# A change to a kernel

A Trainium2 kernel in raw Bass. Each change is traced through the code before it is run; then its result is given, and at the end why.

## The inputs

The reference program's inputs, by name, type and shape:

~~~text
L0_attn_x: float32 [4, 1024, 128]
L0_attn_Wz0: float32 [128, 128]
L0_attn_bz0: float32 [128]
L0_attn_Wh0: float32 [128, 128]
L0_attn_bh0: float32 [128]
L0_attn_Wz1: float32 [128, 128]
L0_attn_bz1: float32 [128]
L0_attn_Wh1: float32 [128, 128]
L0_attn_bh1: float32 [128]
L0_ffn_slot_init: float32 [64, 128]
L0_ffn_w1: float32 [256, 64]
L0_ffn_b1: float32 [64]
L0_ffn_w2: float32 [64, 64]
L0_ffn_b2: float32 [64]
L0_ffn_tau: float32 [1]
L0_ffn_Wih: float32 [384, 128]
L0_ffn_Whh: float32 [384, 128]
L0_ffn_bih: float32 [384]
L0_ffn_bhh: float32 [384]
L0_ffn_wq: float32 [128, 32]
L0_ffn_bq: float32 [32]
L0_ffn_wk: float32 [128, 32]
L0_ffn_bk: float32 [32]
L0_ffn_wv: float32 [128, 128]
L0_ffn_bv: float32 [128]
L0_ffn_ln_g: float32 [128]
L0_ffn_ln_b: float32 [128]
L0_ffn_wvp: float32 [128, 128]
L0_ffn_bvp: float32 [128]
L0_ffn_wo: float32 [128, 128]
L0_ffn_bo: float32 [128]
L1_attn_Wq: float32 [128, 128]
L1_attn_bq: float32 [128]
L1_attn_Wk: float32 [128, 128]
L1_attn_bk: float32 [128]
L1_attn_Wv: float32 [128, 128]
L1_attn_bv: float32 [128]
L1_attn_Wo: float32 [128, 128]
L1_attn_bo: float32 [128]
L1_attn_sample_idx: int32 [35]
L1_ffn_gate_w: float32 [2, 128]
L1_ffn_w1: float32 [2, 128, 512]
L1_ffn_b1: float32 [2, 512]
L1_ffn_w2: float32 [2, 512, 128]
L1_ffn_b2: float32 [2, 128]
L1_ffn_sw1: float32 [128, 512]
L1_ffn_sb1: float32 [512]
L1_ffn_sw2: float32 [512, 128]
L1_ffn_sb2: float32 [128]
L2_attn_Wq: float32 [128, 1024]
L2_attn_bq: float32 [1024]
L2_attn_Wk: float32 [128, 1024]
L2_attn_bk: float32 [1024]
L2_attn_Wv: float32 [128, 1024]
L2_attn_bv: float32 [1024]
L2_attn_Wo: float32 [1024, 128]
L2_attn_bo: float32 [128]
L2_ffn_router_w: float32 [8, 128]
L2_ffn_w13: float32 [8, 128, 512]
L2_ffn_w2: float32 [8, 256, 128]
L3_attn_norm_w: float32 [128]
L3_attn_skip_w: float32 [256, 128]
L3_attn_in_w: float32 [256, 128]
L3_attn_conv_w: float32 [256, 1, 4]
L3_attn_conv_b: float32 [256]
L3_attn_wd1: float32 [64, 256]
L3_attn_wd2: float32 [256, 64]
L3_attn_wd2_b: float32 [256]
L3_attn_wb: float32 [16, 256]
L3_attn_wc: float32 [16, 256]
L3_attn_A_log: float32 [256, 16]
L3_attn_W_D: float32 [256]
L3_attn_out_w: float32 [128, 256]
L3_ffn_Wr: float32 [128, 8]
L3_ffn_br: float32 [8]
L3_ffn_W1: float32 [8, 128, 512]
L3_ffn_b1: float32 [8, 512]
L3_ffn_W2: float32 [8, 512, 128]
L3_ffn_b2: float32 [8, 128]
~~~

## The kernel

This version passes the check below. Parts that the changes do not touch are left out, as marked.

~~~python
import numpy as np
import concourse.bass as bass
from concourse import mybir
from contextlib import ExitStack
F32 = mybir.dt.float32
FR = mybir.dt.float32r
I32 = mybir.dt.int32
ALU = mybir.AluOpType
ACT = mybir.ActivationFunctionType
AX = mybir.AxisListType.X
FILL = -3.0e38
NB, L, D = 4, 1024, 128
T = NB * L
NT = T // 128
CH = 512
NCH = T // CH
# ... lines 17 to 38 left out
LAST = 8
def place():
    off, at, spans = 0, {}, []
    for k, g in enumerate(GROUPS):
# ... lines 43 to 65 left out
class Sig:
    def __init__(self, lent, keys):
        self.sem, first = lent
        self.keys, self.n = list(keys), 0
        self.place = {k: first + j + 1 for j, k in enumerate(self.keys)}
# ... lines 71 to 76 left out
    def at(self, key):
        return self.sem, self.place[key]
class Eng:
    def __init__(self, eng):
        self.eng, self.passed = eng, {}
    def wait_ge(self, sem, n):
        if n > self.passed.get(id(sem), 0):
            self.eng.wait_ge(sem, n)
            self.passed[id(sem)] = n
class Arena:
    def __init__(self, mem, memr, size, at=0):
# ... lines 88 to 97 left out
def ch(ap, i, k=CH):
    return ap[:, i * k:(i + 1) * k]
def tile(ap, i):
    return ap[:, i * 128:(i + 1) * 128]
def turns(takers, n):
    takers = list(takers)
    return {t: (j % n, takers[j - n] if j >= n else None) for j, t in enumerate(takers)}
# ... lines 105 to 108 left out
def build(nc, wp, xT_d, sidx_d, cs_d, vecs_d, out_d):
    at, spans, WN = place()
# ... lines 111 to 125 left out
    for name, n in (("W", WN), ("XT", T), ("XK", T), ("SM", SMN), ("TMP", TN)):
        mem[name] = nc.alloc_sbuf_tensor_at(name, [128, n], F32, offset=base)
        if name in ("W", "XK", "TMP"):
# ... lines 129 to 131 left out
    XT, XK, SM = mem["XT"][:, :], mem["XK"][:, :], mem["SM"][:, :]
    PSALL = nc.alloc_psum_tensor("ps", [128, 4096], F32)[:, :]
    PS = [PSALL[:, i * 512:(i + 1) * 512] for i in range(8)]
# ... lines 135 to 138 left out
    arena_xk = lambda: Arena(mem["XK"], mem["XKr"], T)
    arena_w = lambda o, end: Arena(mem["W"], mem["Wr"], end, o)
    def mm(out, lhsT, rhs, start=True, stop=True, **k):
        return nc.tensor.matmul(out, lhsT, rhs, start=start, stop=stop, **k)
# ... lines 143 to 147 left out
    def act(out, x, f, bias=0.0, scale=1.0, acc=None):
        if acc is None:
            return nc.scalar.activation(out, x, f, bias=bias, scale=scale)
        return nc.scalar.activation(out, x, f, bias=bias, scale=scale, accum_out=acc)
# ... lines 152 to 179 left out
    LN_SRC = lambda k: XK if k == 5 else XT
    LN_ROUTE = {5: ("rwT", 3)}
    LN_ALONE = [k for k in (1, 2, 3, 4, 5, 8) if k <= LAST]
    ln_plans = {}
    for k in LN_ALONE:
        p = ln_plans[k] = [("centre", (k, 0)), ("centre", (k, 1))]
        for i in range(NCH):
            if i + 2 < NCH:
                p.append(("centre", (k, i + 2)))
            p.append(("norm", (k, i)))
            if k == 8:
                continue
            if i > 0:
                p.append(("back", (k, i - 1)))
            if k in LN_ROUTE and i > 1:
                p.append(("route", (k, i - 2)))
        if k < 8:
            p.append(("back", (k, 7)))
# ... lines 198 to 201 left out
    ln_sq = Sig(sem("ln_squares"), of(ln_all, "norm"))
    ln_sd = Sig(sem("ln_deviation"), of(ln_all, "norm"))
    ln_rs = Sig(sem("ln_reciprocal"), of(ln_all, "norm"))
    ln_xk = Sig(sem("ln_normed"), of(ln_all, "norm"))
    ln_tr = Sig(sem("ln_turned"), of(ln_all, "back"))
    ln_xv = Sig(sem("ln_rows_by_dve"), [(k, i) for k, i in of(ln_all, "back") if k not in LN_ROUTE])
    ln_xa = Sig(sem("ln_rows_by_act"), [(k, i) for k, i in of(ln_all, "back") if k in LN_ROUTE])
    ln_xh = Sig(sem("ln_high_parts"), [(k, i) for k, i in of(ln_all, "back") if k in LN_ROUTE])
    ln_xl = Sig(sem("ln_low_parts"), [(k, i) for k, i in of(ln_all, "back") if k in LN_ROUTE])
    ln_lg = Sig(sem("ln_logits"), of(ln_all, "route"))
    def layernorm(k):
# ... lines 213 to 215 left out
        src, plan = LN_SRC(k), ln_plans[k]
        last, routed = k == 8 or k == LAST, k in LN_ROUTE
        if last:
            plan = [(s, a) for s, a in plan if s in ("centre", "norm")]
        pc, pt = PS[0:4], PS[4:7]
        q4 = lambda ap, i: ap[:, 4 * i:4 * i + 4]
        def pe(e):
            for step, (_, i) in plan:
# ... lines 224 to 229 left out
                elif step == "back":
# ... lines 231 to 233 left out
                    for j in range(4):
                        r = turn(tile(pt[i % 3], j), tile(XK, 4 * i + j), w("ident"))
# ... lines 236 to 243 left out
        def scalar(e):
            e.wait_ge(s_eps, 1)
            for step, (_, i) in plan:
                if step == "norm":
                    e.wait_ge(*ln_cen.at((k, i)))
                    for j in range(4):
                        c = 4 * i + j
                        r = act(tile(junk[i % 2], j), tile(pc[i % 4], j), ACT.Square, scale=128 ** -0.5, acc=ss[:, c:c + 1])
                    r.then_inc(*ln_sq((k, i)))
                    e.wait_ge(*ln_sq.at((k, i)))
                    act(q4(sd, i), q4(ss, i), ACT.Sqrt, bias=eps).then_inc(*ln_sd((k, i)))
                elif step == "back" and routed:
                    e.wait_ge(*ln_tr.at((k, i)))
                    acopy(ch(XT, i), pt[i % 3]).then_inc(*ln_xa((k, i)))
        def dve(e):
            for step, (_, i) in plan:
                if step == "norm":
# ... lines 261 to 263 left out
                    tt(g3(ch(XK, i), 4), g3(pc[i % 4], 4), spread(q4(rs, i), 128), ALU.mult).then_inc(*ln_xk((k, i)))
                elif step == "back" and routed:
# ... lines 266 to 270 left out
                elif step == "back":
                    e.wait_ge(*ln_tr.at((k, i)))
                    copy(ch(XT, i), pt[i % 3]).then_inc(*ln_xv((k, i)))
        def sync(e):
            if last:
                for i in range(NCH):
                    e.wait_ge(*ln_xk.at((k, i)))
                    nc.sync.dma_start(out_d.rearrange("b (n p) d -> p (b n) d", p=128)[:, 4 * i:4 * i + 4, :],
                                      g3(ch(XK, i), 4)).then_inc(s_out, 16)
        return dict(pe=pe, dve=dve, act=scalar, sync=sync)
    def stage1():
# ... lines 282 to 291 left out
        bias = Sig(sem("s1_biases"), ("nb", "bh5"))
# ... lines 293 to 298 left out
        before = lambda p, n: seq[p - n]
        def pe(e):
            e.wait_ge(s_w[0], 16)
            for p, (l, i) in enumerate(seq):
# ... lines 303 to 306 left out
                if p >= 4:
                    e.wait_ge(*sg.at(before(p, 4)))
                    e.wait_ge(*gg.at(before(p, 4)))
# ... lines 310 to 312 left out
        def scalar(e):
            e.wait_ge(s_w[0], 16)
            e.wait_ge(*bias.at("bh5"))
            for p, (l, i) in enumerate(seq):
                pz, ph = PS[2 * (p % 4)], PS[2 * (p % 4) + 1]
                e.wait_ge(*zh.at((l, i)))
                if p >= 3:
                    e.wait_ge(*hs.at(before(p, 3)))
                act(Ba[p % 3], pz, ACT.Sigmoid, bias=nb[:, l:l + 1], scale=-1.0)
                act(Bz[p % 3], pz, ACT.Sigmoid, bias=b[:, 2 * l:2 * l + 1])
                act(Bs[p % 3], ph, ACT.Sigmoid, bias=b[:, 2 * l + 1:2 * l + 2]).then_inc(*sg((l, i)))
        def dve(e):
# ... lines 325 to 327 left out
            ts(nb, b2[:, 0, :], -1.0, None, ALU.mult).then_inc(*bias("nb"))
            ts(bh5, b2[:, 1, :], 0.5, None, ALU.add).then_inc(*bias("bh5"))
            e.wait_ge(*bias.at("bh5"))
            for p, (l, i) in enumerate(seq):
                a, z, s, g = Ba[p % 3], Bz[p % 3], Bs[p % 3], Bg[p % 3]
                e.wait_ge(*sg.at((l, i)))
                if p >= 3:
                    e.wait_ge(*hs.at(before(p, 3)))
# ... lines 336 to 355 left out
    def stage2():
# ... lines 357 to 394 left out
        def pe(e):
# ... lines 396 to 404 left out
            def inputs(b):
                e.wait_ge(*alpha.at(2 * b + 1))
                for c in range(8):
                    r = mm(b64(PS[4], b), tile(XK, b * 8 + c), A3[:, b * 8 + c, :], c == 0, c == 7)
# ... lines 409 to 484 left out
        def scalar(e):
            e.wait_ge(*V.at("b1"))
            for i in range(NCH):
                e.wait_ge(*hid.at(i))
                act(hb[i], ph[i % 4][0:64, :], ACT.Gelu, bias=b1p).then_inc(*gelu(i))
# ... lines 490 to 497 left out
            act(gr, c4(PS[6], 0), ACT.Sigmoid, bias=bsum[:, 0:1]).then_inc(*A("gr"))
            act(gz, c4(PS[6], 1), ACT.Sigmoid, bias=bsum[:, 1:2]).then_inc(*A("gz"))
            alpha_rows(0)
            e.wait_ge(*V.at("tn1"))
            act(gn, tn, ACT.Tanh).then_inc(*A("gn"))
            alpha_rows(1)
            e.wait_ge(*V.at("ssub"))
            act(sc, sc, ACT.Exp, scale=32 ** -0.5).then_inc(*A("sexp"))
# ... lines 506 to 508 left out
            for b in range(NB):
                r = act(tile(jk, b), tile(PS[1][0:64, :], b), ACT.Square, scale=128 ** -0.5, acc=ss[:, b:b + 1])
            r.then_inc(*A("ysq"))
            e.wait_ge(*A.at("ysq"))
            act(sd, ss, ACT.Sqrt, bias=eps[0:64, :]).then_inc(*A("ysd"))
# ... lines 514 to 618 left out
    def stage3():
# ... lines 620 to 661 left out
        def keys_values(b):
            yield [("xk", b)]
            for i in range(2):
                yield [("key", (b, i))]
            yield [("vmean", b)]
            for i in range(2):
                yield [("value", (b, i))]
        def ahead(args, name):
            made = 0
            for k in range(len(args)):
# ... lines 672 to 675 left out
                yield out
        def queries(b):
            hots = ahead([(b, g, c) for g in range(2) for c in range(8)], "hot")
            for g in range(2):
                out = []
                for c in range(8):
                    out += next(hots) + [("gather", (b, g, c))]
                    if c % 2:
                        yield out
                        out = []
                yield [("gathered", (b, g))]
                yield [("qproj", (b, g))]
        def put(b):
            yield [("pos", (b, 0)), ("pos", (b, 1))]
            hots = ahead([(b, i, j) for i in range(2) for j in range(5)], "uhot")
            for i in range(2):
                out = []
                for j in range(5):
                    out += next(hots) + [("put", (b, i, j))]
                    if j % 2:
                        yield out
                        out = []
                yield out + [("placed", (b, i))]
                yield [("oproj", (b, i))]
        def chain(*gens):
            for g in gens:
                yield from g
        plan_b1, plan_b2, plan = [], [], []
# ... lines 704 to 755 left out
        takers = []
        for s, a in whole:
            if s in ("key", "vmean", "value", "qproj", "pos", "oproj") or (s == "gather" and a[2] == 0) or (s == "put" and a[2] == 0):
                takers.append((s, a[0:2] if s in ("gather", "put") else a))
        bank3 = turns(takers, 3)
        let_go = {"key": k_act, "vmean": vm_dve, "value": v_dve, "gather": gx_act, "qproj": qp_sum, "pos": ps_act,
                  "put": pl_act, "oproj": op_dve}
        hot_of = turns(picked(whole, "hot", "uhot"), 4)
        bank = lambda s, a: PS[5 + bank3[s, a][0]]
        def bank_free(e, s, a):
            before = bank3[s, a][1]
            if before is not None:
                e.wait_ge(*let_go[before[0]].at(before[1]))
        def measure_pe(e):
            e.wait_ge(s_w[2], 16)
            e.wait_ge(*V.at("so"))
            for b in range(NB):
                for c in range(8):
                    r = mm(PS[6][:, b * 35:(b + 1) * 35], tile(XK, b * 8 + c), SO[:, c * 35:(c + 1) * 35], c == 0, c == 7)
# ... lines 775 to 797 left out
        def side_pe(e, step, a):
            if step == "key":
# ... lines 800 to 803 left out
                mm(bank(step, a), w("aWk"), ch(XT, 2 * b + i)).then_inc(*k_pe(a))
            elif step == "vmean":
                p = bank(step, a)
# ... lines 807 to 812 left out
            elif step == "value":
                b, i = a
                bank_free(e, step, a)
                for j in range(4):
                    r = mm(tile(bank(step, a), j), tile(XT, b * 8 + 4 * i + j), w("aWv"))
                r.then_inc(*v_pe(a))
            elif step == "gather":
                b, g, c = a
                n = (cuts[g][1] - cuts[g][0]) * 16
                p, oh = bank(step, (b, g)), hotb[hot_of["hot", a][0]][:, 0:n]
# ... lines 823 to 828 left out
            elif step == "qproj":
# ... lines 830 to 833 left out
                mm(bank(step, a)[:, 0:(u1 - u0) * 16], w("aWq"), Xs[:, u0 * 16:u1 * 16]).then_inc(*qp_pe(a))
            elif step == "pos":
                b, i = a
                bank_free(e, step, a)
                mm(bank(step, a)[0:112, :], E64[:, b * 112:(b + 1) * 112], ch(posT, i)).then_inc(*ps_pe(a))
            elif step == "put":
                b, i, j = a
                p, oh = bank(step, (b, i)), hotb[hot_of["uhot", a][0]][0:112, :]
# ... lines 842 to 847 left out
            elif step == "oproj":
                bank_free(e, step, a)
                e.wait_ge(*pl_act.at(a))
                mm(bank(step, a), w("aWo"), otb[a[1]]).then_inc(*op_pe(a))
# ... lines 852 to 897 left out
        def side_act(e, step, a):
            if step == "xk":
                if a:
                    e.wait_ge(*k_low.at((a - 1, 1)))
                act(KTb, ch(XT, a, L), ACT.Copy, scale=1.0 / 1024, acc=xmean(a))
                if a:
                    e.wait_ge(*ga_pe.at((a - 1, 1, 7)))
                acopy(XKs[0], ch(XK, a, L)).then_inc(*xk_act(a))
            elif step == "key":
# ... lines 907 to 910 left out
                act(ch(KTb, i), bank(step, a), ACT.Identity, bias=w("abk")).then_inc(*k_act(a))
# ... lines 912 to 915 left out
            elif step == "gathered":
# ... lines 917 to 921 left out
                acopy(Xs[:, u0 * 16:u1 * 16], bank("gather", a)[:, 0:(u1 - u0) * 16]).then_inc(*gx_act(a))
            elif step == "pos":
# ... lines 924 to 927 left out
                acopy(posB[i], bank(step, a)[0:112, :]).then_inc(*ps_act(a))
            elif step == "placed":
# ... lines 930 to 934 left out
                act(otb[i], bank("put", a), ACT.Identity, bias=vmc(b)).then_inc(*pl_act(a))
        def unit_act(e, step, u):
            if step == "score":
                e.wait_ge(*sc_neg.at(u))
                act(PR, PSALL[0:112, 0:1024], ACT.Exp, bias=smax(u, 1), scale=8 ** -0.5, acc=smax(u, 2)).then_inc(*sc_exp(u))
# ... lines 940 to 944 left out
        def scalar(e):
            e.wait_ge(s_w[2], 16)
            for step, a in plan_a:
                if step == "query":
# ... lines 949 to 951 left out
                    act(Qm[a % 3], PS[a % 2], ACT.Identity, bias=w("abq")).then_inc(*q_act(a))
# ... lines 953 to 960 left out
        def side_dve(e, step, a):
            if step == "vmean":
                p = bank(step, a)
# ... lines 964 to 968 left out
            elif step == "value":
# ... lines 970 to 973 left out
                tt(g3(ch(VKs[b % 2], i), 4), g3(bank(step, a), 4), w("abvr").unsqueeze(1).to_broadcast([128, 4, 128]), ALU.add).then_inc(*v_dve(a))
            elif step == "hot":
# ... lines 976 to 978 left out
                k, before = hot_of[step, a]
                if before is not None:
                    e.wait_ge(*(ga_pe if before[0] == "hot" else pu_pe).at(before[1]))
# ... lines 982 to 984 left out
            elif step == "qproj":
# ... lines 986 to 990 left out
                stt(qb.rearrange("p (u h) -> p u h", h=16), bank(step, a)[:, 0:n].rearrange("p (u h) -> p u h", h=16),
# ... lines 992 to 996 left out
            elif step == "uhot":
                b, i, j = a
                k, before = hot_of[step, a]
                e.wait_ge(*ps_act.at((b, i)))
                if before is not None:
                    e.wait_ge(*(ga_pe if before[0] == "hot" else pu_pe).at(before[1]))
                ts(hotb[k][0:112, :], posB[i], w("ucol")[:, j:j + 1], None, ALU.is_equal).then_inc(*uhot(a))
            elif step == "oproj":
# ... lines 1005 to 1009 left out
                stt(x, bank(step, a), w("abo"), x, ALU.add, ALU.add).then_inc(*op_dve(a))
# ... lines 1011 to 1098 left out
        def side_pool(e, step, a):
            if step == "xk":
                e.wait_ge(*xk_act.at(a))
                gtt(XKs[1], ch(XK, a, L), XKs[0].bitcast(F32), ALU.subtract).then_inc(*xk_low(a))
# ... lines 1103 to 1116 left out
    def stage4():
# ... lines 1118 to 1131 left out
        plan, second, pend = [("x", 0), ("choose", 0)], [], []
# ... lines 1133 to 1149 left out
        nth = {a: j for j, a in enumerate(order)}
        back = lambda a, n: order[nth[a] - n]
        wsum = Sig(sem("s4_sums"), ("gate", "gate high", "gate low", "b2a", "b2", "nb a", "nb"))
# ... lines 1153 to 1161 left out
        def pe(e):
            for step, a in plan:
                if step == "choose":
                    e.wait_ge(*wsum.at("gate low"))
# ... lines 1166 to 1169 left out
                elif step == "up":
# ... lines 1171 to 1173 left out
                    if nth[a] >= 5:
                        e.wait_ge(*low.at(back(a, 5)))
# ... lines 1176 to 1189 left out
        def scalar(e):
            e.wait_ge(s_w[2], 16)
            for step, a in plan:
                if step == "up":
                    e.wait_ge(*up_pe.at(a))
                    if nth[a] >= 6:
                        e.wait_ge(*dn_pe.at(back(a, 6)))
                    act(hb[nth[a] % 6][0], PS[nth[a] % 5], ACT.Relu, bias=bias1(a[1])).then_inc(*high(a))
                elif step == "parts":
                    e.wait_ge(*high.at(a))
                    e.wait_ge(*wsum.at("nb"))
                    if nth[a] >= 4:
                        e.wait_ge(*low.at(back(a, 4)))
                    act(rb[nth[a] % 4], hb[nth[a] % 6][0].bitcast(F32), ACT.Identity, bias=nbias(a[1])).then_inc(*q_act(a))
        def dve(e):
            e.wait_ge(s_w[2], 16)
            tt(Gg, w("gate1"), w("gate0"), ALU.subtract).then_inc(*wsum("gate"))
            e.wait_ge(*wsum.at("gate"))
            copy(Gh, Gg).then_inc(*wsum("gate high"))
            e.wait_ge(*wsum.at("gate high"))
            minus(Gl, Gg, Gh).then_inc(*wsum("gate low"))
# ... lines 1211 to 1222 left out
            for step, a in plan:
# ... lines 1224 to 1242 left out
                elif step == "parts":
                    e.wait_ge(*q_act.at(a))
                    if nth[a] >= 6:
                        e.wait_ge(*dn_pe.at(back(a, 6)))
# ... lines 1247 to 1264 left out
    def stage5():
        ar = arena()
        CS, bvr = ar(1024), ar(1024)
        sets = [tuple(ar(n) for n in (2048, 2048, 1024, 2048, 1040)) for _ in range(2)]
# ... lines 1269 to 1288 left out
        def project(m):
            b, g, i = its[m]
            for h in range(2):
                yield [("key", (m, h))]
            for h in range(4):
                yield [("query", (m, h))]
            for c in range(3):
                yield [("value", (m, c))]
            yield [("value", (m, 3))]
# ... lines 1298 to 1302 left out
            yield out
        def finish(m):
            yield [("oturn", (m, 0))]
            yield [("oturn", (m, 1))]
            yield [("oproj", m)]
        plan = [("weights", 0), ("x", (0, 0)), ("x", (0, 1))]
# ... lines 1309 to 1352 left out
        takers = [(s, a) for s, a in plan if s in ("key", "value") or (s == "query" and a[1] % 2 == 0)]
        bank2 = turns(takers, 2)
        sbuf_of = turns(st, 2)
        bank = lambda s, a: PS[bank2[s, a][0]]
        def bank_free(e, s, a):
            before = bank2[s, a][1]
            if before is None:
                return
            s, (m, j) = before
# ... lines 1362 to 1372 left out
        def pe(e):
            for step, a in plan:
                if step in ("key", "query", "value"):
                    m, j = a
                    b, g, i = its[m]
                    Qr, Qe, KT, Ke, Vv = sets[m % 2]
# ... lines 1379 to 1381 left out
                    wt = lambda o: (wh[:, o:o + 128], wl[:, o:o + 128])
                    if step == "key":
                        bank_free(e, step, a)
                        mm3(bank(step, a), wt(256 + 128 * j), (xh, xl)).then_inc(*k_pe(a))
                    elif step == "query" and j % 2 == 0:
                        bank_free(e, step, a)
                        mm3(bank(step, a), wt(64 * j), (xh, xl)).then_inc(*q_pe(a))
                    elif step == "value":
                        p = bank(step, a)
# ... lines 1391 to 1395 left out
                elif step == "score":
                    m, c = divmod(a, 4)
                    Qr, Qe, KT, Ke, Vv = sets[m % 2]
# ... lines 1399 to 1407 left out
                elif step == "state":
                    m, c = divmod(a, 4)
                    Ke, Vv = sets[m % 2][3:]
# ... lines 1411 to 1418 left out
                elif step == "out":
                    m, c = divmod(a, 4)
                    n = chunk(a)
                    Qr, Qe, KT, Ke, Vv = sets[m % 2]
# ... lines 1423 to 1452 left out
        def scalar(e):
            e.wait_ge(s_w[3], 16)
            for step, a in plan:
                if step == "key":
                    m, h = a
                    g, KT = its[m][1], sets[m % 2][2]
                    e.wait_ge(*k_pe.at(a))
                    set_free(e, m)
                    act(ch(KT, h), bank(step, a), ACT.Relu, bias=w("cbk")[:, 2 * g + h:2 * g + h + 1]).then_inc(*k_act(a))
                elif step == "query" and a[1] < 2:
                    m, h = a
                    g, q = its[m][1], ch(sets[m % 2][0], h)
                    bb, p, r0 = w("cbq2")[:, 4 * g + h:4 * g + h + 1], bank(step, (m, 0)), 64 * (h % 2)
                    e.wait_ge(*q_pe.at((m, 0)))
                    set_free(e, m)
                    for r in (0, 64):
                        last = act(q[r:r + 64, :], p[r0:r0 + 64, :], ACT.Relu, bias=bb[r0:r0 + 64, :])
                    last.then_inc(*q_act(a))
                elif step == "value":
                    m, c = a
                    Ke, n = sets[m % 2][3], 4 * its[m][2] + c
                    kk = g3(bank(step, a)[:, 0:256], 4)
                    e.wait_ge(*v_dve.at(a))
                    act(k5(Ke)[:, c, :, 0, :], kk, ACT.Copy, scale=co[:, n:n + 1])
                    act(k5(Ke)[:, c, :, 1, :], kk, ACT.Copy, scale=co[:, 8 + n:9 + n]).then_inc(*v_act(a))
                elif step == "state":
                    k, before = sbuf_of[a]
                    e.wait_ge(*s_pe.at(a))
                    if before is not None:
                        e.wait_ge(*o_pe.at(before + 1))
# ... lines 1483 to 1489 left out
        def dve(e):
            for j, q in enumerate(sets):
# ... lines 1492 to 1494 left out
            for step, a in plan:
                if step == "weights":
# ... lines 1497 to 1499 left out
                    for j, c in enumerate(("cWq", "cWk", "cWv")):
# ... lines 1501 to 1512 left out
                elif step == "query" and a[1] > 1:
                    m, h = a
                    g, q = its[m][1], ch(sets[m % 2][0], h)
                    bb, p, r0 = w("cbq2")[:, 4 * g + h:4 * g + h + 1], bank(step, (m, 2)), 64 * (h % 2)
                    e.wait_ge(*q_pe.at((m, 2)))
                    set_free(e, m)
                    for r in (0, 64):
                        last = ts(q[r:r + 64, :], p[r0:r0 + 64, :], bb[r0:r0 + 64, :], 0.0, ALU.add, ALU.max)
                    last.then_inc(*q_dve(a))
                elif step == "value":
# ... lines 1523 to 1527 left out
                    tt(v5(sets[m % 2][4])[:, c, :, 0:64], g3(bank(step, a)[:, 256:512], 4), g3(bvr[:, o:o + 256], 4), ALU.add).then_inc(*v_dve(a))
# ... lines 1529 to 1548 left out
                elif step == "oproj":
                    b, g, i = its[a]
                    x, y = ch(XT, 2 * b + i), ch(XK, 2 * b + i)
# ... lines 1552 to 1564 left out
        def pool(e):
            e.wait_ge(s_cs, 16)
            for step, a in plan:
                if step == "query":
                    m, h = a
                    i = its[m][2]
                    Qr, Qe = sets[m % 2][0:2]
# ... lines 1572 to 1585 left out
    def moe_plan(k):
        nd, ahead = MOE[k]["nd"], MOE[k]["ahead"]
        plan, second, pend = [], [], []
# ... lines 1589 to 1592 left out
        def down(a):
            _, e, i, c = a
            if c == (nd - 1 if e == 0 else 0):
                plan.append(("gate", (k, e, i)))
# ... lines 1597 to 1653 left out
    gates = of(moe_all, "gate")
# ... lines 1655 to 1660 left out
    def moe_stage(k):
# ... lines 1662 to 1676 left out
        pr, V8, R, rp, cum, msk = rt(NT * 16), rt(64), rt(128), rt(64), rt(64), rt(64)
        m, s, s2 = SM[:, 96:128], SM[:, 128:160], SM[:, 160:192]
        l3, p3, w3 = g3(LG, NT), g3(pr, NT)[:, :, 0:8], g3(WK, NT)
# ... lines 1680 to 1692 left out
        def front(e):
            at_ = lambda name: mr_dve.at((k, name))
            sig = lambda name: mr_dve((k, name))
            nc.vector.memset(pr, FILL)
# ... lines 1697 to 1715 left out
        def route(e, b, r):
# ... lines 1717 to 1719 left out
            if r == 0:
# ... lines 1721 to 1723 left out
                for c in range(8):
                    last = nc.vector.max(V8[:, c * 8:c * 8 + 8], pb[:, c, :])
                last.then_inc(*sig("top"))
# ... lines 1727 to 1740 left out
            elif r == 1:
# ... lines 1742 to 1749 left out
                for c in range(8):
                    last = nc.vector.match_replace(R[:, c * 16:c * 16 + 16], rp[:, c * 8:c * 8 + 8],
                                                   pr[:, (8 * b + c) * 16:(8 * b + c) * 16 + 16], FILL)
                last.then_inc(*sig("replaced"))
# ... lines 1754 to 1764 left out
        plan = moe_plans[k]
        order, gorder = of(plan, "up"), of(plan, "gate")
        nth, gth = {a: j for j, a in enumerate(order)}, {a: j for j, a in enumerate(gorder)}
        back = lambda a, n: order[nth[a] - n]
# ... lines 1769 to 1771 left out
        bank0 = turns([(s, a) for s, a in plan if s in ("gate", "row")], 1)
# ... lines 1773 to 1775 left out
        def bank0_free(e, s, a):
            before = bank0[s, a][1]
            if before is not None:
                e.wait_ge(*(mg_act if before[0] == "gate" else mw_dve).at(before[1]))
        def pe(e):
            for step, a in plan:
# ... lines 1782 to 1789 left out
                elif step == "gate":
# ... lines 1791 to 1795 left out
                elif step == "up":
# ... lines 1797 to 1801 left out
                    if k == 6:
                        if nth[a] >= 3:
                            e.wait_ge(*mo_prod.at(back(a, 3)))
# ... lines 1805 to 1807 left out
                    else:
                        if nth[a] >= 5:
                            e.wait_ge(*low(back(a, 5)))
# ... lines 1811 to 1821 left out
        def scalar(e):
            for step, a in plan:
# ... lines 1824 to 1832 left out
                elif step == "gate":
# ... lines 1834 to 1837 left out
                elif step == "up" and k == 6:
                    e.wait_ge(*mo_up.at(a))
                    if nth[a] >= 2:
                        e.wait_ge(*mo_prod.at(back(a, 2)))
                    act(sb[nth[a] % 2], pairs[nth[a] % 3][0], ACT.Silu).then_inc(*mo_silu(a))
                elif step == "up":
                    e.wait_ge(*mo_up.at(a))
                    if nth[a] >= NH:
                        e.wait_ge(*mo_down.at(back(a, NH)))
                    act(hb[nth[a] % NH][0], ups[nth[a] % 5], ACT.Relu, bias=B1[:, unit(a)]).then_inc(*mo_high(a))
                elif step == "parts" and k == 6:
                    e.wait_ge(*mo_prod.at(a))
                    if nth[a] >= NH:
                        e.wait_ge(*mo_down.at(back(a, NH)))
                    acopy(hb[nth[a] % NH][0], fb[nth[a] % 3]).then_inc(*mo_high(a))
                elif step == "parts" and a[3] < 3:
                    e.wait_ge(*mo_high.at(a))
                    e.wait_ge(*mo_nb.at("nb"))
                    if nth[a] >= 4:
                        e.wait_ge(*low(back(a, 4)))
                    act(rb[nth[a] % 4], hb[nth[a] % NH][0].bitcast(F32), ACT.Identity, bias=nB1[:, unit(a)]).then_inc(*mo_qact(a))
        def dve(e):
# ... lines 1860 to 1865 left out
            for step, a in plan:
# ... lines 1867 to 1874 left out
                elif step == "up" and k == 6:
                    e.wait_ge(*mo_silu.at(a))
                    e.wait_ge(*mo_up2.at(a))
                    if nth[a] >= 3:
                        e.wait_ge(*low(back(a, 3)))
                    tt(fb[nth[a] % 3], pairs[nth[a] % 3][1], sb[nth[a] % 2], ALU.mult).then_inc(*mo_prod(a))
                elif step == "parts" and k == 8:
                    if a[3] == 3:
                        e.wait_ge(*mo_high.at(a))
                        if nth[a] >= 4:
                            e.wait_ge(*low(back(a, 4)))
                        ts(rb[nth[a] % 4], hb[nth[a] % NH][0].bitcast(F32), nB1[:, unit(a)], None, ALU.add).then_inc(*mo_qdve(a))
                    e.wait_ge(*(mo_qdve if a[3] == 3 else mo_qact).at(a))
                    if nth[a] >= NH:
                        e.wait_ge(*mo_down.at(back(a, NH)))
# ... lines 1890 to 1934 left out
    def scan_stage():
        negA, car, ss = SM[:, 244:276], SM[:, 276:308], SM[:, 0:32]
        root = lambda i: SM[:, 372 + 8 * i:380 + 8 * i]
        q4 = lambda ap, i: ap[:, 4 * i:4 * i + 4]
        ar = Arena(mem["TMP"], mem["TMPr"], TN - 256)
        sets = [tuple(ar(1024) for _ in range(4)) for _ in range(2)]
        ev = ar(1024)
        d1 = ar(512, 64)
        Bb, Ub, Hb, Cb = ([ar(512) for _ in range(n)] for n in (4, 6, 4, 4))
        Cr = [ar(512) for _ in range(2)]
        pC, pn, Ab, Yp, pr = PS[1], PS[2], (PS[0], PS[3], PS[4]), PS[5:7], PS[7]
        skT, cb = w("skT"), SM[:, 328:330]
        Bw = [ar(512, 32), ar(512, 32)]
        BCs = [ar(512, 64, FR), ar(512, 64, FR)]
        s2 = ar(32, 64, FR)
        GN = NCH * 16
        by_pool = lambda g: g % 16 % 3 == 1
        pool_turn = {g: j for j, g in enumerate(g for g in range(GN) if by_pool(g))}
        read_turn = {g: j for j, g in enumerate(g for g in range(GN) if not by_pool(g))}
        by_turn = [g for g in range(GN) if by_pool(g)]
        reads = [g for g in range(GN) if not by_pool(g)]
        def prepare(i):
            yield [("open", (i, 0))]
            yield [("gate", (i, 0)), ("conv", (i, 0))]
            yield [("conv_out", (i, 0))]
            yield [("shut", (i, 0)), ("open", (i, 1))]
            yield [("gate", (i, 1)), ("conv", (i, 1))]
# ... lines 1962 to 1968 stand in the diff
            yield [("dx", i)]
        NORM = {6: ("centre", "square", "root", "norm", "back", "rows", "back2", "rows2"),
                7: ("centre", "square", "root", "norm", "back", "rows", "logits")}
# ... lines 1972 to 1981 stand in the diff
                plan.append(("head", g + 2))
            if 0 <= g + 1 < GN:
                plan.append(("decay", g + 1))
            if 0 <= g < GN:
                plan.append(("body", g))
            if 16 <= g and g % 16 == 1:
                plan.append(("result", g // 16 - 1))
            if 0 <= g - 1 < GN:
                plan.append(("tail", g - 1))
                if (g - 1) % 16 == 15:
# ... lines 1992 to 1997 stand in the diff
                plan += next(nxt, [])
            i, j = divmod(g, 16)
            if 1 <= i < NCH and 2 <= j < 9:
                plan.append(norm(7, i - 1)[j - 2])
            if g >= 0 and i + 2 < NCH and j >= 9:
                plan += norm(6, i + 2)[j - 9:j - 8] if j < 15 else norm(6, i + 2)[6:8]
        plan.append(("result", NCH - 1))
        plan += norm(7, NCH - 1)
        oe = of(plan, "open")
        const = Sig(sem("s7_constants"), ("bias", "select", "A"))
        s_aexp = Sig(sem("s7_decay_exp"), ("A",))
        sk_pe, sk_act, cv_pe, xt_act, ev_act, gt_dve = (
            Sig(sem("s7_" + n), oe) for n in ("skip_pe", "skip_tanh", "conv_pe", "x_tanh", "x_half", "skip_gate"))
        xs_dve = Sig(sem("s7_x"), of(plan, "shut"))
        I = range(NCH)
        rk_pe, rk_dve, bc_pe, bh_dve, bc_dve, ex_act, ln_act, dl_dve, dx_pool, out_pe, res_dve = (
            Sig(sem("s7_" + n), I) for n in ("rank_pe", "rank", "bc_pe", "bc_high", "bc", "delta_exp", "delta_log", "delta", "dx", "out_pe", "out"))
        de_pe, mx_dve, ab_act = (Sig(sem("s7_delta_" + n), of(plan, "delta")) for n in ("pe", "max", "abs"))
        z_dve, zg_dve = (Sig(sem("s7_y_" + n), [(i, e) for i in I for e in range(2)]) for n in ("skip", "gated"))
        G = range(GN)
        GE = [(g, e) for g in G for e in range(2)]
        c_pe, raw_act = Sig(sem("s7_c_pe"), [g for g in G if not by_pool(g)]), Sig(sem("s7_b_rows"), I)
        a_act, u_pool, h_dve, y_pe = (Sig(sem("s7_" + n), GE) for n in ("decay", "input", "state", "y_sum"))
        hc_dve, hc_pool = (Sig(sem("s7_read_" + n), [(g, e) for g, e in GE if by_pool(g) == p]) for n, p in (("dve", False), ("pool", True)))
        read = lambda g, x: (hc_pool if by_pool(g) else hc_dve).at((g, x))
        c_act = Sig(sem("s7_carried"), [(g, e) for g, e in GE if g // 16 % 2 == 0])
        n_cen, n_sq, n_x = (Sig(sem("s7_norm_" + n), of(plan, p)) for n, p in (("centred", "centre"), ("squares", "square"), ("normed", "norm")))
        n_va, n_rt, n_tr = (Sig(sem("s7_norm_" + n), of(plan, p)) for n, p in (("variance", "root"), ("root", "root"), ("turned", "back")))
        n_xa, n_tr2, n_xk = (Sig(sem("s7_norm_" + n), of(plan, p)) for n, p in (("rows", "rows"), ("turned2", "back2"), ("rows2", "rows2")))
        n_lg, n_lgs = (Sig(sem("s7_norm_" + n), of(plan, "logits")) for n in ("logits", "logits_kept"))
        taps = Sig(sem("s7_taps"), ("taps",))
        norms_in_turn = of(plan, "centre")
        norm_let_go = {a: norms_in_turn[j - 1] if j else None for j, a in enumerate(norms_in_turn)}
        takers = []
        for s, a in plan:
            if s == "open":
# ... lines 2034 to 2044 stand in the diff
            if i >= 2:
                e.wait_ge(*out_pe.at(i - 2))
        def pe(e):
            e.wait_ge(s_w[5], 16)
            for step, a in plan:
                if step == "centre":
                    n, i = a
                    last = norm_let_go[a]
                    if last is not None:
                        e.wait_ge(*(n_xk.at(last) if last[0] == 6 else n_lgs.at(last)))
                    if n == 7:
                        e.wait_ge(*res_dve.at(i))
                    for j in range(4):
                        r = mm(tile(pn, j), tile(XT, 4 * i + j), w("cen"))
                    r.then_inc(*n_cen(a))
                elif step == "back":
                    n, i = a
                    x = ch(XK, turning[i][0] if n == 6 else i)
                    e.wait_ge(*n_x.at(a))
                    for j in range(4):
                        r = turn(tile(pn, j), tile(x, j), w("ident"))
                    r.then_inc(*n_tr(a))
                elif step == "logits":
                    i = a[1]
                    e.wait_ge(*n_xa.at(a))
                    e.wait_ge(s_w[LATE], 16)
                    for j in range(4):
                        r = mm(pn[:, 8 * j:8 * j + 8], tile(XT, 4 * i + j), w("Wr"))
                    r.then_inc(*n_lg(a))
                elif step == "back2":
                    n, i = a
                    x = ch(XK, turning[i][1])
                    e.wait_ge(*n_xa.at(a))
                    for j in range(4):
                        r = turn(tile(pn, j), tile(x, j), w("ident"))
                    r.then_inc(*n_tr2(a))
                elif step == "open":
                    i, x = a
                    bank_free(e, "skip", a)
                    e.wait_ge(*n_xk.at((6, i)))
                    mm(bank("skip", a), tile(skT, x), ch(XK, i)).then_inc(*sk_pe(a))
                elif step == "conv":
# ... lines 2087 to 2099 stand in the diff
                    e.wait_ge(*xs_dve.at((a, 1)))
                    for x in range(2):
                        r = mm(bank(step, a)[0:64, :], w("wd1T")[:, x * 64:(x + 1) * 64], ch(sets[a % 2][1], x), x == 0, x == 1)
                    r.then_inc(*rk_pe(a))
                elif step == "bc":
                    bank_free(e, step, a)
                    for x in range(2):
                        r = mm(bank(step, a)[0:32, :], w("wbcT")[:, x * 32:(x + 1) * 32], ch(sets[a % 2][1], x), x == 0, x == 1)
                    r.then_inc(*bc_pe(a))
                elif step == "delta":
                    i, x = a
                    bank_free(e, step, a)
                    e.wait_ge(*rk_dve.at(i))
                    mm(bank(step, a), tile(w("wd2T"), x), d1).then_inc(*de_pe(a))
                elif step == "read" and not by_pool(a):
                    i, n = divmod(a, 16)
                    BC, r = BCs[i % 2], read_turn[a]
                    e.wait_ge(*bc_dve.at(i))
                    e.wait_ge(*const.at("select"))
                    if r >= 1:
                        e.wait_ge(*hc_dve.at((reads[r - 1], 1)))
                    mm(pC, s2[:, 16 + n:17 + n].to_broadcast([64, 128]), BC).then_inc(*c_pe(a))
                elif step == "tail":
                    i, n = divmod(a, 16)
                    for x in range(2):
# ... lines 2125 to 2130 stand in the diff
                    e.wait_ge(*zg_dve.at((a, 1)))
                    for x in range(2):
                        r = mm(bank(step, a), tile(w("outT"), x), ch(sets[a % 2][2], x), x == 0, x == 1)
                    r.then_inc(*out_pe(a))
        def carry(e, g, x):
            if g >= 0 and g // 16 % 2 == 0:
                j = x * 16 + g % 16
                e.wait_ge(*h_dve.at((g, x)))
                acopy(car[:, j:j + 1], Hb[(2 * g + x) % 4][:, 511:512]).then_inc(*c_act((g, x)))
        def scalar(e):
            e.wait_ge(s_w[5], 16)
            act(negA, w("Alog"), ACT.Exp).then_inc(*s_aexp("A"))
            e.wait_ge(*const.at("A"))
            for step, a in plan:
                if step == "square":
                    n, i = a
                    junk = ch(XK, turning[i][0] if n == 6 else i)
                    e.wait_ge(*n_cen.at(a))
                    for j in range(4):
                        c = 4 * i + j
                        r = act(tile(junk, j), tile(pn, j), ACT.Square, scale=128 ** -0.5, acc=ss[:, c:c + 1])
                    r.then_inc(*n_sq(a))
                elif step == "norm":
                    n, i = a
                    e.wait_ge(*n_rt.at(a))
                    for j in range(4 if n == 6 else 0):
                        act(tile(ch(XK, turning[i][1]), j), tile(pn, j), ACT.Copy, scale=root(i)[:, 4 + j:5 + j])
                    x = ch(XK, turning[i][0] if n == 6 else i)
                    for j in range(4):
                        r = act(tile(x, j), tile(pn, j), ACT.Copy, scale=root(i)[:, j:j + 1])
                    r.then_inc(*n_x(a))
                elif step == "rows":
                    e.wait_ge(*n_tr.at(a))
                    acopy(ch(XT, a[1]), pn).then_inc(*n_xa(a))
                elif step == "logits":
                    i = a[1]
                    e.wait_ge(*n_lg.at(a))
                    acopy(LG[:, 32 * i:32 * i + 32], pn[:, 0:32]).then_inc(*n_lgs(a))
                elif step == "rows2":
                    e.wait_ge(*n_tr2.at(a))
                    act(ch(XK, a[1]), pn, ACT.Copy, scale=w("normw")).then_inc(*n_xk(a))
                elif step == "open":
                    i, x = a
                    sk = ch(sets[i % 2][0], x)
                    e.wait_ge(*sk_pe.at(a))
                    set_free(e, i)
                    act(sk, bank("skip", a), ACT.Tanh, scale=0.5).then_inc(*sk_act(a))
                elif step == "conv_out":
# ... lines 2179 to 2188 stand in the diff
                    e.wait_ge(*xs_dve.at((i, x)))
                    act(ch(ev, x), bank("delta", a), ACT.Abs, bias=w("wd2b")[:, x:x + 1]).then_inc(*ab_act(a))
                elif step == "explog":
                    e.wait_ge(*ab_act.at((a, 1)))
                    act(ev, ev, ACT.Exp, scale=-1.0).then_inc(*ex_act(a))
                    e.wait_ge(*ex_act.at(a))
                    act(ev, ev, ACT.Ln, bias=1.0).then_inc(*ln_act(a))
                elif step == "bc_out":
                    e.wait_ge(*bh_dve.at(a))
                    if a >= 2:
                        e.wait_ge(s_row[a % 2], 16 * (a // 2))
                    acopy(Bw[a % 2], bank("bc", a)[0:32, :]).then_inc(*raw_act(a))
                elif step == "decay":
                    i, n = divmod(a, 16)
                    dl = sets[i % 2][2]
                    for x in range(2):
                        carry(e, a - 1, x)
                        q = 2 * a + x
# ... lines 2207 to 2212 stand in the diff
            copy(s2, w("ss2")).then_inc(*const("select"))
            e.wait_ge(*s_aexp.at("A"))
            ts(negA, negA, -1.0, None, ALU.mult).then_inc(*const("A"))
            e.wait_ge(s_conv, 16)
            tt(g3(Wtap, 4), g3(Wtap, 4), w("inT").unsqueeze(1).to_broadcast([128, 4, 256]), ALU.mult).then_inc(*taps("taps"))
            for step, a in plan:
                if step == "gate":
                    i, x = a
                    sk = ch(sets[i % 2][0], x)
                    e.wait_ge(*sk_act.at(a))
                    stt(sk, sk, 1.0, bank("skip", a), ALU.add, ALU.mult).then_inc(*gt_dve(a))
                elif step == "shut":
                    i, x = a
                    xs = ch(sets[i % 2][1], x)
                    e.wait_ge(*ev_act.at(a))
                    stt(xs, xs, 1.0, ch(ev, x), ALU.add, ALU.mult).then_inc(*xs_dve(a))
                elif step == "rank_out":
                    e.wait_ge(*rk_pe.at(a))
                    if a:
                        e.wait_ge(*de_pe.at((a - 1, 1)))
                    copy(d1, bank("rank", a)[0:64, :]).then_inc(*rk_dve(a))
                elif step == "bc_out":
                    BC, p = BCs[a % 2], bank("bc", a)
# ... lines 2236 to 2241 stand in the diff
                elif step == "softplus":
                    i, x = a
                    e.wait_ge(*de_pe.at(a))
                    set_free(e, i)
                    ts(ch(sets[i % 2][2], x), bank("delta", a), w("wd2b")[:, x:x + 1], 0.0, ALU.add, ALU.max).then_inc(*mx_dve(a))
                elif step == "dx":
                    dl = sets[a % 2][2]
                    e.wait_ge(*ln_act.at(a))
                    e.wait_ge(*mx_dve.at((a, 1)))
                    tt(dl, dl, ev, ALU.add).then_inc(*dl_dve(a))
                elif step == "body":
                    i, n = divmod(a, 16)
                    for x in range(2):
                        q, j = 2 * a + x, x * 16 + n
                        first = 0.0 if i % 2 == 0 else car[:, j:j + 1]
                        e.wait_ge(*a_act.at((a, x)))
                        e.wait_ge(*u_pool.at((a, x)))
                        if a >= 2 and (a - 2) // 16 % 2 == 0:
                            e.wait_ge(*c_act.at((a - 2, x)))
                        if i % 2:
                            e.wait_ge(*c_act.at((a - 16, x)))
                        if a >= 2:
                            e.wait_ge(*read(a - 2, x))
                        nc.vector.tensor_tensor_scan(Hb[q % 4], Ab[q % 3], Ub[q % 6], first, ALU.mult, ALU.add).then_inc(*h_dve((a, x)))
                    for x in range(0 if by_pool(a) else 2):
                        q = 2 * a + x
# ... lines 2268 to 2272 left out
                elif step == "output":
                    sk, xs, dl, dx = sets[a % 2]
# ... lines 2275 to 2282 left out
                elif step == "result":
# ... lines 2284 to 2286 left out
                    stt(x, x, 2.0, bank("output", a), ALU.mult, ALU.add).then_inc(*res_dve(a))
        def pool(e):
            e.wait_ge(s_eps, 2)
            for step, a in plan:
# ... lines 2291 to 2299 left out
                elif step == "dx":
                    sk, xs, dl, dx = sets[a % 2]
                    e.wait_ge(*dl_dve.at(a))
                    gtt(dx, dl, xs, ALU.mult).then_inc(*dx_pool(a))
                elif step == "head":
                    i, n = divmod(a, 16)
                    dx = sets[i % 2][3]
                    e.wait_ge(s_row_in[a % 4], 16 * (a // 4 + 1))
                    e.wait_ge(*dx_pool.at(i))
                    for x in range(2):
# ... lines 2310 to 2312 left out
                        gtt(Ub[q % 6], ch(dx, x), Bb[a % 4], ALU.mult).then_inc(*u_pool((a, x)))
# ... lines 2314 to 2322 left out
        def sync(e):
            e.wait_ge(*me_w.at((6, 7, "low")))
            nc.sync.dma_start(Wtap, vecs_d[2:3, :].partition_broadcast(128)).then_inc(s_conv, 16)
            for step, a in plan:
                if step == "bc_out":
# ... lines 2328 to 2346 left out
    for g, (a, b) in enumerate(spans):
# ... lines 2348 to 2506 left out
~~~

## The check

Each version is built for the chip and then run in the instruction-level simulator with its race detector on. The run must end, and the outputs must be finite and agree with the reference within bounds. A version can fail by a data race, a semaphore race, a deadlock, NaN or inf, wrong values, a read of memory that it has not written, or a refusal by the build. The simulator fills memory that was never written with NaN and refuses most reads of bytes that still belong to an earlier tile. The race detector takes semaphore waits and drains, with what follows from them, as order. Queue order serves between TensorE's matmuls and transposes, except in the row-tile case below; on another engine it does not order a compute instruction's write after an earlier compute instruction's read, whatever the distance. It also counts as data races, when nothing orders them, two engines on one PSUM bank and 32-partition quadrant, reads included; two matmuls from different row tiles of one tiling mode into one bank and quadrant; and two Pool instructions in which different Q7 cores both read or both write the same 16 partitions, the cores being counted from each operand's start partition. A wait on an engine's compute instruction covers its earlier compute instructions. Most reads of SBUF or PSUM bytes last written under another tensor's name are refused, padding included.

## Change 1, to the kernel above

~~~diff
--- before.py
+++ after.py
@@ -1962,7 +1962,7 @@
             yield [("conv_out", (i, 1))]
             yield [("shut", (i, 1)), ("rank", i)]
             yield [("rank_out", i), ("bc", i)]
-            yield [("delta", (i, 0)), ("bc_out", i)]
+            yield [("delta", (i, 0)), ("bc_out", i), ("bc_low", i)]
             yield [("softplus", (i, 0)), ("delta", (i, 1))]
             yield [("softplus", (i, 1))]
             yield [("explog", i)]
@@ -1972,10 +1972,12 @@
         norm = lambda n, i: [(s, (n, i)) for s in NORM[n]]
         turning = {i: ((i + 1) % NCH, (i + 2) % NCH) for i in range(NCH)}
         turning[6], turning[7] = (7, 2), (5, 3)
-        plan = norm(6, 0)
-        for j, y in enumerate(prepare(0)):
-            plan += y
-            plan += norm(6, 1)[j:j + 1]
+        both = lambda s: [(s, (0, 0)), (s, (0, 1))]
+        plan = norm(6, 0) + both("conv") + both("conv_out") + both("shut") + norm(6, 1)[:3]
+        plan += [("rank", 0), ("bc", 0), ("rank_out", 0), ("bc_out", 0)] + both("delta")
+        plan += [("softplus", (0, 0)), ("bc_low", 0), ("softplus", (0, 1)), ("explog", 0), ("dx", 0)]
+        beside = {-1: [("open", (0, 0))] + norm(6, 1)[3:4], 0: [("gate", (0, 0)), ("open", (0, 1))] + norm(6, 1)[4:6],
+                  1: [("gate", (0, 1))] + norm(6, 1)[6:]}
         nxt = None
         for g in range(-2, GN + 1):
             if g + 2 < GN:
@@ -1992,7 +1994,8 @@
                     plan.append(("output", (g - 1) // 16))
             if 0 <= g + 1 < GN:
                 plan.append(("read", g + 1))
-            if g >= 0 and g % 16 == 1 and g // 16 + 1 < NCH:
+            plan += beside.get(g, [])
+            if g >= 0 and g % 16 == (1 if g >= 16 else 2) and g // 16 + 1 < NCH:
                 nxt = prepare(g // 16 + 1)
             if nxt is not None and g % 16 != 0:
                 plan += next(nxt, [])
@@ -2034,11 +2037,16 @@
                 takers.append(("skip", a))
             elif s in ("conv", "rank", "bc", "delta", "output"):
                 takers.append((s, a))
-        before = turns(takers, 1)
+        first_bank = {("conv", (0, 0)): 7, ("conv", (0, 1)): 5, ("rank", 0): 6, ("bc", 0): 4, ("delta", (0, 0)): 7, ("delta", (0, 1)): 5,}
+        bank_no = lambda s, a: first_bank.get((s, a), 7)
+        before, holder = {}, {}
+        for t in takers:
+            before[t] = holder.get(bank_no(*t))
+            holder[bank_no(*t)] = t
         let_go = {"skip": gt_dve, "conv": ev_act, "rank": rk_dve, "bc": bc_dve, "delta": ab_act, "output": res_dve}
-        bank = lambda s, a: pr
+        bank = lambda s, a: PS[bank_no(s, a)]
         def bank_free(e, s, a):
-            last = before[s, a][1]
+            last = before[s, a]
             if last is not None:
                 e.wait_ge(*let_go[last[0]].at(last[1]))
         def set_free(e, i):
@@ -2087,13 +2095,14 @@
                     i, x = a
                     bank_free(e, "conv", a)
                     e.wait_ge(*taps.at("taps"))
+                    e.wait_ge(*n_xk.at((6, i)))
                     for back in range(4):
                         o = 512 * i - back
                         wt = Wtap[:, (3 - back) * 256 + 128 * x:(3 - back) * 256 + 128 * x + 128]
                         if i % 2:
-                            r = mm(pr, wt, XK[:, o:o + 512], back == 0, back == 3)
+                            r = mm(bank("conv", a), wt, XK[:, o:o + 512], back == 0, back == 3)
                         else:
-                            r = mm(pr[:, back:512], wt, XK[:, 512 * i:o + 512], back == 0, back == 3)
+                            r = mm(bank("conv", a)[:, back:512], wt, XK[:, 512 * i:o + 512], back == 0, back == 3)
                     r.then_inc(*cv_pe(a))
                 elif step == "rank":
                     bank_free(e, step, a)
@@ -2125,6 +2134,8 @@
                         e.wait_ge(*read(a, x))
                         if n == 0 and i:
                             e.wait_ge(*z_dve.at((i - 1, 1)))
+                        if a == 0:
+                            e.wait_ge(*(rk_dve.at(0) if x else ab_act.at((0, 1))))
                         mm(Yp[x], w("ident"), Cb[(2 * a + x) % 4], n == 0, n == 15).then_inc(*y_pe((a, x)))
                 elif step == "output":
                     bank_free(e, step, a)
@@ -2179,10 +2190,10 @@
                     i, x = a
                     e.wait_ge(*cv_pe.at(a))
                     set_free(e, i)
-                    act(ch(sets[i % 2][1], x), pr, ACT.Tanh, scale=0.5, bias=cb[:, x:x + 1]).then_inc(*xt_act(a))
+                    act(ch(sets[i % 2][1], x), bank("conv", a), ACT.Tanh, scale=0.5, bias=cb[:, x:x + 1]).then_inc(*xt_act(a))
                     if i:
                         e.wait_ge(*dl_dve.at(i - 1))
-                    act(ch(ev, x), pr, ACT.Identity, scale=0.5, bias=cb[:, x:x + 1]).then_inc(*ev_act(a))
+                    act(ch(ev, x), bank("conv", a), ACT.Identity, scale=0.5, bias=cb[:, x:x + 1]).then_inc(*ev_act(a))
                 elif step == "softplus":
                     i, x = a
                     e.wait_ge(*mx_dve.at(a))
@@ -2207,6 +2218,8 @@
                         e.wait_ge(*dl_dve.at(i))
                         if q >= 3:
                             e.wait_ge(*h_dve.at(GE[q - 3]))
+                        if q == 2:
+                            e.wait_ge(*bc_dve.at(0))
                         act(Ab[q % 3], ch(dl, x), ACT.Exp, scale=negA[:, x * 16 + n:x * 16 + n + 1]).then_inc(*a_act((a, x)))
         def dve(e):
             ts(cb, w("convb"), 0.5, None, ALU.mult).then_inc(*const("bias"))
@@ -2236,6 +2249,8 @@
                     e.wait_ge(*bc_pe.at(a))
                     set_free(e, a)
                     copy(BC[0:32, :], p[0:32, :]).then_inc(*bh_dve(a))
+                elif step == "bc_low":
+                    BC, p = BCs[a % 2], bank("bc", a)
                     e.wait_ge(*bh_dve.at(a))
                     e.wait_ge(*raw_act.at(a))
                     minus(BC[32:64, :], p[0:32, :], BC[0:32, :]).then_inc(*bc_dve(a))
~~~

### Trace

1. The hunks, in order.
 - `prepare`: `bc_out` loses its second half, which becomes a new step `bc_low` in the same yield.
 - Plan head: chunk 0 gets a hand-written sequence, with its `open`/`gate` steps and the rest of `norm(6, 1)` moved into `beside` at g = -1, 0, 1.
 - Loop tail: `beside` is appended, and `prepare(1)` is created at g = 2 instead of g = 1. Later chunks still start at g % 16 == 1.
 - Banks: `first_bank` puts chunk 0's conv in banks 7 and 5, rank in 6, bc in 4, delta in 7 and 5. All other takers use bank 7. `before` is rebuilt per bank.
 - `conv` on PE: a new wait on `n_xk`, and outputs through `bank("conv", a)`.
 - `tail`: for a = 0, waits on `ab_act` (x = 0) and `rk_dve` (x = 1).
 - `conv_out`: reads through `bank`.
 - `decay`: q = 2 waits on `bc_dve.at(0)`.
 - DVE: the new `bc_low` branch.

2. Does splitting `bc_out` lose an order? `bc_out` on DVE keeps `bc_pe`, `set_free` and the copy with `bh_dve`. ACT waits `bh_dve` before `acopy(Bw...)`, which raises `raw_act`. `bc_low` waits `bh_dve` and `raw_act` before `minus`, which raises `bc_dve`. In chunk 0, DVE runs `softplus (0,0)` between the halves. That needs `de_pe((0,0))`, from a PE matmul that waits on `rk_dve` and on bank 7's `ev_act((0,0))`, both earlier. Every wait has an earlier producer, and DVE and ACT do not read the bc bank together.

3. Are the shared banks handed over safely in chunk 0? The takers run conv00(7), conv01(5), rank(6), bc(4), delta00(7), delta01(5), then skip00(7).
 - delta00 waits `ev_act((0,0))` and delta01 waits `ev_act((0,1))`, the last reads of the conv banks.
 - skip00 waits `ab_act((0,0))`. ACT's Abs in turn waits `mx_dve`, so DVE's read is covered too.
 - Bank 5 is `Yp[0]`. The first tail matmul waits `ab_act((0,1))`.
 - Bank 6 is `Yp[1]`. It waits `rk_dve.at(0)`, the only reader of rank.
 - Bank 4 is `Ab[2]`, first written at q = 2. That waits `bc_dve.at(0)`, after both the DVE and ACT reads.

 The Trainium skill's PSUM page says two engines in one bank and quadrant collide even on reads. These waits separate each hand-over.

4. Could stage 6 still own banks 4 to 6? conv (0,0) waits `taps`, a DVE instruction issued after DVE's stage-6 work, and `n_xk((6,0))`, an ACT instruction after ACT's. A wait on an engine's compute instruction covers its earlier compute instructions, so reads by those two engines are behind it. PE's own earlier writes are in queue order; the row-tile details of the earlier stage lie in omitted lines.

5. Is `conv` ordered after its input? `n_xk` comes from `rows2`, the last write of XK chunk 0, and the new wait supplies what the moved `open` used to give. `norm(6, 1)` squares write chunk 2, which `norm(6, 0)` used through `turning[0] = (1, 2)`. Its `centre` waits `n_xk((6,0))`, behind `back2`'s read of chunk 2. `open (0,0)` later reads XK chunk 0, while `rows2` of `(6,1)` writes chunk 1. That closes.

6. Do the signal orders agree with the keys? `oe` follows `open`: (0,0) at g = -1, (0,1) at g = 0, then (1,0) at g = 2. conv, conv_out and gate appear in that same order. `rows2` of `(6,1)` falls at g = 1, ahead of `open (1,0)`, which waits for it.

7. Does the delayed `prepare(1)` still finish in time? Its yields are counted from the listing and the hunk:
 - 0 open0
 - 1 gate0, conv0
 - 2 conv_out0
 - 3 shut0, open1
 - 4 gate1, conv1
 - 5 conv_out1
 - 6 shut1, rank
 - 7 rank_out, bc
 - 8 delta0, bc_out, bc_low
 - 9 softplus0, delta1
 - 10 softplus1
 - 11 explog
 - 12 dx

 That is 13 yields. `nxt` is created at g = 2 and `plan += next(nxt, [])` runs in the same iteration, since g % 16 is 2. Yield k therefore lands at g = 2 + k, and `("dx", 1)` lands at the end of iteration g = 14.

8. Who needs `dx` of chunk 1 first? Each iteration begins with `if g + 2 < GN: plan.append(("head", g + 2))`. At g = 14 this appends `("head", 16)`, before that iteration's tail appends `("dx", 1)`. In `pool`, `head` does `i, n = divmod(16, 16)`, so i = 1 and n = 0, and then `e.wait_ge(*dx_pool.at(i))`. `dx_pool` is incremented only by `gtt(dx, dl, xs, ALU.mult).then_inc(*dx_pool(a))`, in the `dx` branch of the same `pool` loop over the same plan. So Pool stops at head 16, waiting for value 2 of `dx_pool` (I = range(NCH), so key 1 is place 2 from a fresh count). The instruction that raises it stands later in Pool's own program.

9. Is there another path that raises it? The signal is keyed by chunk, and chunk 0's `dx` supplies only the first increment. `Eng.wait_ge` drops a wait only when an equal or higher value was already passed. Heads 0 to 15 passed only place 1, so the wait is emitted. Nothing sorts the printed plan between its construction and the loops, and the Trainium skill's overview gives each engine its own instruction stream and program counter, so Pool cannot reach the later `dx` instruction.

10. Checking the count against the old timing: a start at g = 1 puts dx at g = 13, one iteration ahead of head 16 at g = 14. For chunk 2, the start at g = 17 puts dx at g = 29, ahead of head 32 at g = 30. The old schedule had no spare iteration, and only chunk 1 has been moved one later.

11. The consequence: u_pool for (16, x) never arrives, so DVE's `body` 16 waits for ever, and the other engines follow. Nothing before g = 14 depends on this, so the first fifteen or so steps run and then the kernel stops.

12. Weighing: the bank moves, the split of `bc_out` and the reordered norm steps are each closed by a wait on the printed lines. The riskiest of these was `Yp[0]` in bank 5, closed by `ab_act.at((0, 1))`. The self-wait of Pool at head 16 is certain on every schedule. The forecast is a deadlock.

Verdict before the run: it deadlocks (chance of passing: 3 in 100).

### Result

The version deadlocked.

~~~text
DeadlockException: Deadlock detected!
simulate(): machine quiescent with 19 timeline(s) still parked — deadlock:
  Core 0: PL waits for an instruction of its own.
  Core 0: PL is stuck at I-26807 (TensorTensor, kernel.py:158): s2_weight_sum (Sem177) is 109 and must be >= 110. PL I-26810 (TensorTensor, kernel.py:158) would add 1, but comes 2 instructions after this wait, on the same engine; 6 more instructions would add to it.
  Core 0: SP is stuck at I-27901 (EventSemaphore, just before kernel.py:2354): s3_pos_pe (Sem188) is 168 an
~~~

## Trying a fix

Steps 8 to 10 found it. Pool at head 16 (I-26807) waits for place 2 of `dx_pool`, here 110 on the lent s2_weight_sum, which stands at 109. Its own chunk-1 `dx`, I-26810, comes two instructions later. The six further increments are chunks 2 to 7. SP's entry is cut.

~~~diff
--- before.py
+++ after.py
@@ -1996,5 +1996,5 @@
                 plan.append(("read", g + 1))
             plan += beside.get(g, [])
-            if g >= 0 and g % 16 == (1 if g >= 16 else 2) and g // 16 + 1 < NCH:
+            if g >= 0 and g % 16 == 1 and g // 16 + 1 < NCH:
                 nxt = prepare(g // 16 + 1)
             if nxt is not None and g % 16 != 0:
~~~

With the start at g = 1 the thirteenth yield, `dx` of chunk 1, lands at g = 13, before head 16 at g = 14. `beside[1]` is appended first, so `gate (0, 1)` and `rows2` of (6, 1) still precede `open (1, 0)`, which waits for both. Key and bank orders stay the same. The remaining risk is a fault after g = 14 or in a left-out line, which the deadlock could have hidden; it seems small. Chance of passing: 88 in 100.

The patched version passed the check.

The run confirms that chunk 1's start at g = 1 removes the deadlock, and that none shows after g = 14; the patched version was not run on a chip. The patch cures the fault by plan order and adds no wait. It gives up the one-iteration delay of `prepare(1)`, so `open (1, 0)` now follows `rows2` of (6, 1) in the same iteration, where in change 1 it came one iteration later. No run tested the other hunks alone, so none is proven separately.

## Why change 1 failed

The deciding rule is that a wait can be met only by an increment that its own engine does not issue later. `dx_pool` is raised on Pool alone, so a `dx` must stand ahead of its chunk's first `head` in the plan. The Trainium skill's PSUM page calls the GpSimd queue strict FIFO, so a chip would hang too (not run). Before the change, the common start at `g % 16 == 1` kept that order.

The trace in hindsight. The forecast was right. Steps 7 and 8 decided it, and they hold.

Step 8's "waiting for value 2 of `dx_pool`" takes a fresh count. `Sig` starts from `first`, which it takes from `lent`, and the message's 110 for place 2 puts `first` at 108. The shortfall is one increment either way.

Step 4 rested on left-out lines for the earlier stage's order. The first run settles the Pool self-wait but stops before the later chunks. The patched version leaves the bank hand-overs of step 3 unchanged and passes with them.

To carry over. When a change delays a stepwise-generated sequence in a shared plan, count its yields to the last one. Check that, on the engine that issues an increment of the sequence, every wait that needs this increment still stands after it, and that waits on other engines close no cycle.
